# A change to a kernel

A Trainium2 kernel in Tile for eight cores. Each change is traced through the code before it is run; then its result is given, and at the end why.

## The inputs

From the reference program:

~~~python
kernel_name = 'mk_seq_postln_d1_jaxref_r4_5dc73c'
_drawn_inputs = setup_float32
def setup_float32(seed: int=0):
    np.random.seed(seed)
    _w = jnp.asarray
    def _L0_attn_setup():
        import jax, jax.numpy as jnp
        import numpy as np
        B, L, D = (8, 1024, 256)
        key = jax.random.key(0)
        k1, k2, k3, k4, k5 = jax.random.split(key, 5)
        s = 1.0 / np.sqrt(D)
        return {'x': jax.random.normal(k1, (B, L, D), dtype=jnp.float32), 'Wg': jax.random.uniform(k2, (1, D), dtype=jnp.float32, minval=-s, maxval=s), 'bg': jax.random.uniform(k3, (1,), dtype=jnp.float32, minval=-s, maxval=s), 'Wout': jax.random.uniform(k4, (D, D), dtype=jnp.float32, minval=-s, maxval=s), 'bout': jax.random.uniform(k5, (D,), dtype=jnp.float32, minval=-s, maxval=s)}
    _L0_attn_in = _L0_attn_setup()
    def _L0_ffn_setup():
        import jax, jax.numpy as jnp
        import numpy as np
        DIM = 256
        def _reference_tuple_inner(x, W_r, W_k, W_v, mu_r, mu_k):
            B, T, C = x.shape
            x_prev = jnp.concatenate([jnp.zeros((B, 1, C), x.dtype), x[:, :-1, :]], axis=1)
            xr = mu_r * x + (1.0 - mu_r) * x_prev
            xk = mu_k * x + (1.0 - mu_k) * x_prev
            r = jax.nn.sigmoid(jnp.einsum('btc,dc->btd', xr, W_r))
            k = jnp.einsum('btc,dc->btd', xk, W_k)
            k_act = jnp.square(jax.nn.relu(k))
            out = r * jnp.einsum('btc,dc->btd', k_act, W_v)
            new_state = x[:, -1, :]
            return (out, new_state)
        key = jax.random.key(0)
        ks = jax.random.split(key, 6)
        B, T, C = (8, 512, DIM)
        x = jax.random.normal(ks[0], (B, T, C), dtype=jnp.float32)
        s = 1.0 / np.sqrt(C)
        W_r = jax.random.uniform(ks[1], (C, C), jnp.float32, -s, s)
        W_k = jax.random.uniform(ks[2], (C, C), jnp.float32, -s, s)
        W_v = jax.random.uniform(ks[3], (C, C), jnp.float32, -s, s)
        mu_r = jax.random.uniform(ks[4], (C,), jnp.float32)
        mu_k = jax.random.uniform(ks[5], (C,), jnp.float32)
        return {'x': x, 'W_r': W_r, 'W_k': W_k, 'W_v': W_v, 'mu_r': mu_r, 'mu_k': mu_k}
    _L0_ffn_in = _L0_ffn_setup()
    _d = {'L0_attn_x': _L0_attn_in['x'], 'L0_attn_Wg': _L0_attn_in['Wg'], 'L0_attn_bg': _L0_attn_in['bg'], 'L0_attn_Wout': _L0_attn_in['Wout'], 'L0_attn_bout': _L0_attn_in['bout'], 'L0_ffn_W_r': _L0_ffn_in['W_r'], 'L0_ffn_W_k': _L0_ffn_in['W_k'], 'L0_ffn_W_v': _L0_ffn_in['W_v'], 'L0_ffn_mu_r': _L0_ffn_in['mu_r'], 'L0_ffn_mu_k': _L0_ffn_in['mu_k']}
    _x0 = _d['L0_attn_x']
    _d['L0_attn_x'] = jax.random.normal(jax.random.fold_in(jax.random.key(0), 1), (2, 2048, 256), dtype=_x0.dtype)
    del _x0
    return _d
def setup_float32(seed=0):
    import zlib
    import numpy as np
    out = dict(_drawn_inputs(seed))
    spreads = {}
    factors = {'L0_ffn_W_r': 3.084, 'L0_ffn_mu_r': 6.452}
    for name, (base, spread) in spreads.items():
        noise = np.random.default_rng([zlib.crc32(name.encode()), seed]).standard_normal(out[name].shape)
        drawn = base * np.exp(spread * noise) if base else spread * noise
        out[name] = jnp.asarray(drawn.astype(out[name].dtype))
    for name, factor in factors.items():
        out[name] = (out[name] * factor).astype(out[name].dtype)
    return out
def setup_inputs():
    return {k: jnp.asarray(v).astype(jnp.bfloat16) for k, v in setup_float32(0).items()}
~~~

## The kernel

This version passes the check below.

~~~python
from contextlib import ExitStack
from concourse import bass, mybir
from concourse.libnrt import (
    PhysicalAddress,
    get_dma_mask_from_physical,
    logical_to_physical_core_id,
)
from concourse.masks import make_identity
BF = mybir.dt.bfloat16
F32 = mybir.dt.float32
ACT = mybir.ActivationFunctionType
OP = mybir.AluOpType
POOL = mybir.EngineType.Pool
SP = mybir.EngineType.SP
NODE = 128
P = 128
T = 512
C = 256
NT = 4
EPS = 1e-5
N_WARM = 4
def input_shard_spec():
    return {"L0_attn_x": ("core_a", ("core_b", "hbm"), None)}
def _phys(node_id_4):
    return [logical_to_physical_core_id(lg, node_id_4, trn_type="TRN2") for lg in range(NODE)]
def _mask(src, dst, taken, n):
    free = get_dma_mask_from_physical(src, dst) & ~taken
    es = [e for e in range(16) if free >> e & 1][:n]
    assert len(es) == n
    return sum(1 << e for e in es)
def kernel(tc, ins, outs):
    nc = tc.nc
    x = ins["L0_attn_x"]
    out = outs[0]
    n_arms = NODE if _phys(0) == _phys(1) else 4 * NODE
    H = T // 2
    with ExitStack() as es:
        cst = es.enter_context(tc.sbuf_pool(name="cst", bufs=1))
        sb = es.enter_context(tc.sbuf_pool(name="sb", bufs=1))
        wk = es.enter_context(tc.sbuf_pool(name="wk", bufs=8))
        psy = es.enter_context(tc.psum_pool(name="psy", bufs=1))
        ps = es.enter_context(tc.psum_pool(name="ps", bufs=3))
        es.enter_context(
            tc.manual_schedule(
                engines={
                    mybir.EngineType.PE,
                    mybir.EngineType.Activation,
                    mybir.EngineType.DVE,
                    mybir.EngineType.Pool,
                }
            )
        )
        def bank(shape, dt, name, at="r"):
            if at == "r":
                return ps.tile(shape, dt, name=name, tag="r")
            return psy.tile(shape, dt, name=name, tag=at)
        rcvE = sb.tile([3, C], BF, name="rcvE")
        rcvP = sb.tile([3, 2], F32, name="rcvP")
        rcvX = sb.tile([1, C], BF, name="rcvX")
        dumE = sb.tile([1, 3, C], BF, name="dumE")
        dumP = sb.tile([3, 2], F32, name="dumP")
        dumX = sb.tile([1, C], BF, name="dumX")
        gat = [sb.tile([P, 8, C], BF, name=f"gat{j}") for j in range(NT)]
        o = [sb.tile([P, C], BF, name=f"o{j}") for j in range(NT)]
        xn = sb.tile([P, NT, C], BF, name="xn")
        xv = x[0].rearrange("(j p) c -> p j c", p=P)
        for i in range(2):
            nc.sync.dma_start(out=xn[:, 2 * i : 2 * i + 2, :], in_=xv[:, 2 * i : 2 * i + 2, :])
        wg = cst.tile([P, 2], BF, name="wg")
        bg = cst.tile([P, 1], BF, name="bg")
        wnat = {}
        mus = {}
        def load_w(k):
            w = cst.tile([P, 2, C], BF, name="n_" + k)
            nc.sync.dma_start(out=w[:], in_=ins[k].rearrange("(h p) c -> p h c", p=P))
            wnat[k] = w
        def load_mu(k):
            m = cst.tile([P, 2], BF, name="b_" + k)
            nc.sync.dma_start(out=m[:], in_=ins[k].rearrange("(h p) -> p h", p=P))
            mus[k] = m
        load_w("L0_attn_Wout")
        load_w("L0_ffn_W_k")
        bout = cst.tile([1, C], BF, name="bout")
        nc.sync.dma_start(out=bout[:], in_=ins["L0_attn_bout"][None, :])
        load_mu("L0_ffn_mu_k")
        load_mu("L0_ffn_mu_r")
        load_w("L0_ffn_W_r")
        load_w("L0_ffn_W_v")
        warm = cst.tile([P, T], BF, name="warm")
        nc.vector.memset(warm[:], 0.0)
        scr = cst.tile([P, 1], F32, name="scr")
        nc.scalar.activation(scr[:], warm[:, 0:1], ACT.Sigmoid)
        nc.gpsimd.dma_start(out=wg[:], in_=ins["L0_attn_Wg"][0].rearrange("(h p) -> p h", p=P))
        nc.gpsimd.dma_start(out=bg[:], in_=ins["L0_attn_bg"][None, :].broadcast_to([P, 1]))
        imp = cst.tile([P, H], BF, name="imp")
        nc.vector.memset(imp[:, P:H], 0.0)
        make_identity(nc, imp[:, 0:P])
        ident = imp[:, 0:P]
        nc.vector.memset(rcvE[:], 0.0)
        nc.vector.memset(rcvP[:], 1.0)
        nc.vector.memset(rcvX[:], 0.0)
        ones = cst.tile([1, P], BF, name="ones")
        nc.vector.memset(ones[:], 1.0)
        mhalf = cst.tile([P, 2], F32, name="mhalf")
        nc.vector.memset(mhalf[:], -0.5)
        wps = bank([P, T], F32, "wps", "w")
        def warm_pe(t, n, w=T):
            for _ in range(n):
                nc.tensor.matmul(t[:, 0:w], warm[:, 0:P], warm[:, 0:w], start=True, stop=True)
        warm_pe(wps, N_WARM)
        with tc.collective(
            replica_groups=[list(range(8))],
            shared_outs=[t[:] for t in (rcvE, rcvP, rcvX, dumE, dumP, dumX, *gat)],
            sems=3 + NT,
        ) as cc:
            semE, semP, semX = cc.sems[0:3]
            semG = cc.sems[3:]
            def arms(engines):
                for arm in tc.SwitchCoreId(engines, n=n_arms):
                    phys = _phys(arm.node_id_4 & 1)
                    r = arm.logical % 8
                    yield phys, arm.logical - r, r
            def send(phys, src, dst, out_ap, in_ap, sem, mask):
                pa = PhysicalAddress.from_phys(phys[dst])
                cc.remote_dma(out_ap, in_ap, remote_sem=sem, pid=pa.pnc, routing_id=pa.rid, dma_engine_mask=mask)
            xT = sb.tile([P, 2, T], BF, name="xT")
            wgb = cst.tile([P, 2, P], BF, name="wgb")
            fbg = cst.tile([P, 2], F32, name="fbg")
            for h in range(2):
                nc.gpsimd.tensor_copy(wgb[:, h, :], wg[:, h : h + 1].broadcast_to([P, P]))
            nc.gpsimd.tensor_scalar(fbg[:, 1:2], bg[:], -1.0, None, OP.mult)
            nc.gpsimd.tensor_copy(fbg[:, 0:1], bg[:])
            for t in range(2):
                for h in range(2):
                    pt = bank([P, H], BF, f"pt{t}{h}", f"y{2 * t + h}")
                    for i in range(2):
                        nc.tensor.transpose(pt[:, i * P : (i + 1) * P], xn[:, 2 * t + i, h * P : (h + 1) * P], ident)
                    cp = nc.scalar.copy if h == 0 else nc.vector.tensor_copy
                    cp(xT[:, h, t * H : (t + 1) * H], pt[:])
            def w_transpose(k, at="r"):
                pt = bank([P, 2, C], BF, "wpt" + k, at)
                for i in range(2):
                    for q in range(2):
                        nc.tensor.transpose(pt[:, i, q * P : (q + 1) * P], wnat[k][:, q, i * P : (i + 1) * P], ident)
                return pt
            wop = w_transpose("L0_attn_Wout")
            woT = cst.tile([P, 2, C], BF, name="woT")
            nc.vector.tensor_copy(woT[:], wop[:])
            a = sb.tile([P, T], F32, name="a")
            g = sb.tile([P, NT], F32, name="g")
            def gate(t):
                z = bank([P, H], F32, f"z{t}")
                for h in range(2):
                    nc.tensor.matmul(z[:], wgb[:, h, :], xT[:, h, t * H : (t + 1) * H], start=h == 0, stop=h == 1)
                nc.scalar.activation(a[:, t * H : (t + 1) * H], z[:], ACT.Sigmoid, bias=fbg[:, 1:2], scale=-1.0)
            gate(0)
            zc = bank([P, NT], F32, "zc", "w")
            for j in range(NT):
                for h in range(2):
                    nc.tensor.matmul(
                        zc[:, j : j + 1], xT[:, h, j * P : (j + 1) * P], wg[:, h : h + 1], start=h == 0, stop=h == 1
                    )
            nc.scalar.activation(g[:], zc[:], ACT.Sigmoid, bias=fbg[:, 0:1])
            gate(1)
            A = [sb.tile([P, H if j % 2 == 0 else P], BF, name=f"A{j}") for j in range(NT)]
            for j in range(NT):
                lo = j * P
                n = A[j].shape[1]
                nc.vector.tensor_tensor_scan(A[j][:], a[:, lo : lo + n], imp[:, 0:n], 0.0, OP.mult, OP.add)
            xw = sb.tile([P, NT, C], BF, name="xw")
            for j in range(NT):
                xp = bank([P, C], F32, f"xp{j}", "r" if j < 3 else "w")
                for h in range(2):
                    nc.tensor.matmul(xp[:], xT[:, h, j * P : (j + 1) * P], woT[:, h, :], start=h == 0, stop=h == 1)
                nc.scalar.mul(xw[:, j, :], xp[:], g[:, j : j + 1])
            y = [bank([P, C], F32, f"y{j}", f"y{j}") for j in range(NT)]
            def acc(j, lhsT, rhs, start=False):
                nc.tensor.matmul(y[j][:], lhsT, rhs, start=start, stop=True, skip_group_check=True)
            def dec(i, j):
                off = (j - i) * P
                return A[i][:, off : off + P]
            sc = sb.tile([1, 2, 3], BF, name="sc")
            nc.gpsimd.tensor_copy(sc[:, 0, :], a[0:1, 0:1].broadcast_to([1, 3]))
            pa = sb.tile([1, 1], F32, name="pa")
            nc.gpsimd.tensor_tensor(pa[:], a[0:1, 0:1], a[0:1, H : H + 1], OP.mult)
            nc.gpsimd.tensor_tensor(
                sc[:, 1, :], pa[:].broadcast_to([1, 3]), A[0][0:1, H - 1 : H].broadcast_to([1, 3]), OP.mult
            )
            m12 = {}
            for mk in ("L0_ffn_mu_k", "L0_ffn_mu_r"):
                mc = cst.tile([P, 2], F32, name="mc_" + mk)
                md = cst.tile([P, 2], F32, name="md_" + mk)
                nc.gpsimd.tensor_copy(mc[:], mus[mk][:])
                nc.gpsimd.tensor_scalar(md[:], mc[:], -1.0, 1.0, OP.mult, OP.add)
                m12[mk] = (mc, md)
            def resid(j):
                acc(j, ident, xn[:, j, :], start=True)
            ewA = bank([1, C], F32, "ewA")
            nc.tensor.matmul(ewA[:], A[0][:, H - 1 : H], xw[:, 0, :], start=True, stop=False)
            resid(0)
            resid(1)
            nc.tensor.matmul(ewA[:], A[1][:, P - 1 : P], xw[:, 1, :], start=False, stop=True)
            payA = sb.tile([1, C], BF, name="payA")
            nc.vector.tensor_scalar(payA[:], ewA[:], a[0:1, H : H + 1], None, OP.mult)
            bc = bank([3, T], F32, "bc")
            nc.tensor.matmul(bc[:, 0:H], sc[:, 0, :], A[0][0:1, :], start=True, stop=True)
            nc.tensor.matmul(bc[:, H:T], sc[:, 1, :], A[2][0:1, :], start=True, stop=True)
            pp = sb.tile([3, 1], F32, name="pp")
            nc.vector.tensor_copy(pp[:], bc[:, T - 1 : T])
            ew = bank([1, C], F32, "ew")
            nc.tensor.matmul(ew[:], A[2][:, H - 1 : H], xw[:, 2, :], start=True, stop=False)
            nc.tensor.matmul(ew[:], A[3][:, P - 1 : P], xw[:, 3, :], start=False, stop=False)
            wkp = w_transpose("L0_ffn_W_k", "w")
            nc.tensor.matmul(ew[:], A[2][0:1, H - 1 : H], payA[:], start=False, stop=True)
            payE = sb.tile([1, C], BF, name="payE")
            nc.scalar.copy(payE[:], ew[:])
            wrp = w_transpose("L0_ffn_W_r")
            resid(2)
            resid(3)
            for j in (0, 1):
                for i in range(0, j + 1):
                    acc(j, dec(i, j), xw[:, i, :])
            for phys, base, r in arms([POOL]):
                s, me = r % 4, base + r
                b4 = base + r - s
                taken = 0
                for d in (1, 2):
                    dst = b4 + (s + d) % 4
                    m = _mask(phys[me], phys[dst], taken, 1)
                    taken |= m
                    tgt = rcvP if s + d < 4 else dumP
                    if d == 1:
                        send(phys, me, dst, tgt[1:3, 0:1], pp[0:2, :], semP, m)
                    else:
                        send(phys, me, dst, tgt[2:3, 1:2], pp[0:1, :], semP, m)
                for d in (1, 2, 3):
                    dst = b4 + (s + d) % 4
                    m = _mask(phys[me], phys[dst], taken, 1)
                    taken |= m
                    tgt = rcvE[d - 1 : d, :] if s + d < 4 else dumE[0:1, d - 1, :]
                    send(phys, me, dst, tgt, payE[:], semE, m)
            for j in (2, 3):
                for i in range(2, j + 1):
                    acc(j, dec(i, j), xw[:, i, :])
            for j in (2, 3):
                acc(j, A[2][0:1, (j - 2) * P : (j - 1) * P], payA[:])
            for j in range(NT):
                acc(j, ones[:], bout[:])
            wk1 = cst.tile([P, 2, C], BF, name="wk1")
            wk2 = cst.tile([P, 2, C], BF, name="wk2")
            wr1 = cst.tile([P, 2, C], BF, name="wr1")
            wr2 = cst.tile([P, 2, C], BF, name="wr2")
            wvT = cst.tile([P, 2, C], BF, name="wvT")
            for m, w in enumerate((wk1, wk2)):
                for i in range(2):
                    nc.vector.tensor_scalar(w[:, i, :], wkp[:, i, :], m12["L0_ffn_mu_k"][m][:, i : i + 1], None, OP.mult)
            for m, w in enumerate((wr1, wr2)):
                for i in range(2):
                    nc.scalar.mul(w[:, i, :], wrp[:, i, :], m12["L0_ffn_mu_r"][m][:, i : i + 1])
            wvp = w_transpose("L0_ffn_W_v", "w")
            nc.scalar.copy(wvT[:], wvp[:])
            cc.wait_inc(semP, 2, acquire=[rcvP[:], dumP[:]])
            cAc = sb.tile([3, T], BF, name="cAc")
            nc.vector.tensor_scalar(cAc[:], bc[:], rcvP[:, 0:1], rcvP[:, 1:2], OP.mult, OP.mult)
            cc.wait_inc(semE, 3, acquire=[rcvE[:], dumE[:]])
            L = (0, 1, 3, 2)
            for j in L:
                acc(j, cAc[:, j * P : (j + 1) * P], rcvE[:])
            wps2 = bank([P, T], F32, "wps2")
            warm_pe(wps2, 9)
            x1 = sb.tile([P, NT, C], BF, name="x1")
            x1T = sb.tile([P, 2, T + 2], BF, name="x1T")
            st1 = {}
            def stats1(j0, j1):
                mv = wk.tile([P, 2, 2], F32, name="mv1")
                sts = []
                for j in (j0, j1):
                    st = wk.tile([P, 6], F32, name="st")
                    nc.vector.bn_stats(st[:], y[j][:])
                    sts.append(st)
                for n, st in enumerate(sts):
                    nc.vector.bn_aggr(mv[:, n, :], st[:])
                ve = wk.tile([P, 2], F32, name="ve1")
                nc.vector.tensor_scalar(ve[:], mv[:, :, 1], EPS, None, OP.add)
                rs = wk.tile([P, 2], F32, name="rs1")
                nc.gpsimd.tensor_tensor(rs[:], ve[:], mhalf[:], OP.pow)
                mn = wk.tile([P, 1], F32, name="mn1")
                nc.vector.tensor_scalar(mn[:], mv[:, 1, 0:1], -1.0, None, OP.mult)
                nm = wk.tile([P, 1], F32, name="nm1")
                nc.gpsimd.tensor_tensor(nm[:], mn[:], rs[:, 1:2], OP.mult)
                for n, j in enumerate((j0, j1)):
                    st1[j] = (mv[:, n, 0:1], rs[:, n : n + 1], nm[:])
            def norm1(j, act=False):
                m, rs, nm = st1[j]
                if act:
                    nc.scalar.activation(x1[:, j, :], y[j][:], ACT.Identity, bias=nm, scale=rs)
                else:
                    nc.vector.tensor_scalar(x1[:, j, :], y[j][:], m, rs, OP.subtract, OP.mult)
            def tr1(j, cp):
                pt = bank([P, 2, P], BF, "x1pt")
                for h in range(2):
                    nc.tensor.transpose(pt[:, h, :], x1[:, j, h * P : (h + 1) * P], ident)
                cp(x1T[:, :, 2 + j * P : 2 + (j + 1) * P], pt[:])
            def send_x():
                for phys, base, r in arms([POOL]):
                    s, me = r % 4, base + r
                    dst = base + r - s + (s + 1) % 4
                    tgt = rcvX if s < 3 else dumX
                    send(phys, me, dst, tgt[:], x1[P - 1 : P, 3, :], semX, _mask(phys[me], phys[dst], 0, 1))
            def halo():
                cc.wait_inc(semX, 1, acquire=[rcvX[:], dumX[:]])
                hp = bank([P, 2], F32, "hp")
                for h in range(2):
                    nc.tensor.matmul(hp[:, h : h + 1], rcvX[:, h * P : (h + 1) * P], ones[:, 0:1], start=True, stop=True)
                nc.scalar.copy(x1T[:, :, 1:2], hp[:])
            kps, rps, kas, rgs, vps, st2, y2s = {}, {}, {}, {}, {}, {}, {}
            where = {0: ("y0", "y1"), 1: ("y3", "y2"), 2: ("r", "r"), 3: ("y3", "y2")}
            def mm_k(j, parts=(0, 1), kr=(0, 1)):
                srcs = [[x1T[:, h, 2 - p + j * P : 2 - p + (j + 1) * P] for h in range(2)] for p in range(2)]
                if 0 in parts and 0 in kr:
                    kps[j] = bank([P, 2, P], F32, "kp", where[j][0])
                    rps[j] = bank([P, C], F32, "rp", where[j][1])
                def mm(out_, lhsT, rhs, first):
                    nc.tensor.matmul(out_, lhsT, rhs, start=first, stop=True, skip_group_check=True)
                for p in parts if 0 in kr else ():
                    for q in range(2):
                        for h in range(2):
                            w = (wk1, wk2)[p]
                            mm(kps[j][:, q, :], w[:, h, q * P : (q + 1) * P], srcs[p][h], p == 0 and q == 0 and h == 0)
                for p in parts if 1 in kr else ():
                    for h in range(2):
                        mm(rps[j][:], srcs[p][h], (wr1, wr2)[p][:, h, :], p == 0 and h == 0)
            def act_k(j):
                kr = wk.tile([P, 2, P], BF, name="kr")
                ka = wk.tile([P, 2, P], BF, name="ka")
                nc.scalar.activation(kr[:], kps[j][:], ACT.Relu)
                nc.scalar.activation(ka[:], kr[:], ACT.Square)
                kas[j] = ka
            def act_r(j):
                rg = wk.tile([P, C], F32, name="rg")
                nc.scalar.activation(rg[:], rps[j][:], ACT.Sigmoid)
                rgs[j] = rg
            def mm_v(j):
                vp = bank([P, C], F32, "vp", "w" if j in (1, 3) else "r")
                for q in range(2):
                    nc.tensor.matmul(vp[:], kas[j][:, q, :], wvT[:, q, :], start=q == 0, stop=q == 1)
                vps[j] = vp
            def dve_y(j, last=False):
                rv = wk.tile([P, C], BF, name="rv")
                nc.vector.tensor_tensor(rv[:], vps[j][:], rgs[j][:], OP.mult)
                y2 = wk.tile([P, C], BF, name="y2")
                nc.vector.tensor_tensor(y2[:], rv[:], x1[:, j, :], OP.add)
                y2s[j] = y2
                st = wk.tile([P, 6], F32, name="st")
                mv = wk.tile([P, 2], F32, name="mv")
                ve = wk.tile([P, 1], F32, name="ve")
                rs = wk.tile([P, 1], F32, name="rs")
                nc.vector.bn_stats(st[:], y2[:])
                nc.vector.bn_aggr(mv[:], st[:])
                (nc.vector if last else nc.gpsimd).tensor_scalar(ve[:], mv[:, 1:2], EPS, None, OP.add)
                nc.gpsimd.tensor_tensor(rs[:], ve[:], mhalf[:, 0:1], OP.pow)
                nm = None
                if not last:
                    nm = wk.tile([P, 1], F32, name="nm")
                    nc.gpsimd.tensor_tensor(ve[:], mv[:, 0:1], rs[:], OP.mult)
                    nc.gpsimd.tensor_scalar(nm[:], ve[:], -1.0, None, OP.mult)
                st2[j] = (mv, rs, nm)
            def norm2(j):
                mv, rs, nm = st2[j]
                if nm is None:
                    nc.vector.tensor_scalar(o[j][:], y2s[j][:], mv[:, 0:1], rs[:], OP.subtract, OP.mult)
                else:
                    nc.scalar.activation(o[j][:], y2s[j][:], ACT.Identity, bias=nm[:], scale=rs[:])
            incs = {}
            def send_o(j):
                incs[j] = cc.remote_dma_broadcast_einops(
                    gat[j][:], o[j][:], remote_sem=semG[j], repeat="R p f -> S p R f"
                )
            ca, cv = nc.scalar.copy, nc.vector.tensor_copy
            stats1(0, 1)
            stats1(3, 2)
            norm1(0)
            norm1(1, True)
            tr1(0, ca)
            warm_pe(wps2, 2)
            tr1(1, ca)
            norm1(3)
            send_x()
            mm_k(0, (0,))
            norm1(2, True)
            tr1(3, cv)
            mm_k(1, kr=(0,))
            tr1(2, cv)
            mm_k(1, kr=(1,))
            act_k(1)
            act_r(1)
            mm_k(2)
            mm_v(1)
            act_k(2)
            act_r(2)
            dve_y(1)
            mm_k(3)
            mm_v(2)
            halo()
            act_k(3)
            act_r(3)
            dve_y(2)
            mm_k(0, (1,))
            mm_v(3)
            norm2(1)
            send_o(1)
            act_k(0)
            act_r(0)
            dve_y(3)
            mm_v(0)
            norm2(2)
            send_o(2)
            dve_y(0, True)
            norm2(3)
            send_o(3)
            norm2(0)
            send_o(0)
            outv = out.rearrange("b (s j p) c -> j p (b s) c", s=4, j=NT, p=P)
            for j in (1, 2, 3, 0):
                cc.wait_inc(semG[j], incs[j], acquire=[gat[j][:]])
            for phys, base, r in arms([SP]):
                if r == 0:
                    for j in (1, 2, 3, 0):
                        nc.sync.dma_start(out=outv[j], in_=gat[j][:])
~~~

## The check

Each version is built for the chip and then run in the instruction-level simulator with its race detector on. The run must end, and the outputs must be finite and agree with the reference within bounds. A version can fail by a data race, a semaphore race, a deadlock, NaN or inf, wrong values, a read of memory that it has not written, or a refusal by the build. The simulator fills memory that was never written with NaN and refuses most reads of bytes that still belong to an earlier tile. Tile gives a tile its slot at its first write; tiles of one tag take their slots in the order in which the code first writes them, while other ready work may be reordered; a deadlock over slots is found when the kernel is built. The race detector takes semaphore waits and drains, with what follows from them, as order. Queue order serves between TensorE's matmuls and transposes, except in the row-tile case below; on another engine it does not order a compute instruction's write after an earlier compute instruction's read, whatever the distance. It also counts as data races, when nothing orders them, two engines on one PSUM bank and 32-partition quadrant, reads included; two matmuls from different row tiles of one tiling mode into one bank and quadrant; and two Pool instructions in which different Q7 cores both read or both write the same 16 partitions, the cores being counted from each operand's start partition. A wait on an engine's compute instruction covers its earlier compute instructions. Most reads of SBUF or PSUM bytes last written under another tensor's name are refused, padding included.

## Change 1, to the kernel above

~~~diff
--- before.py
+++ after.py
@@ -54,7 +54,7 @@
             if at == "r":
                 return ps.tile(shape, dt, name=name, tag="r")
             return psy.tile(shape, dt, name=name, tag=at)
-        rcvE = sb.tile([3, C], BF, name="rcvE")
+        rcvE = sb.tile([4, C], BF, name="rcvE")
         rcvP = sb.tile([3, 2], F32, name="rcvP")
         rcvX = sb.tile([1, C], BF, name="rcvX")
         dumE = sb.tile([1, 3, C], BF, name="dumE")
@@ -80,8 +80,6 @@
             mus[k] = m
         load_w("L0_attn_Wout")
         load_w("L0_ffn_W_k")
-        bout = cst.tile([1, C], BF, name="bout")
-        nc.sync.dma_start(out=bout[:], in_=ins["L0_attn_bout"][None, :])
         load_mu("L0_ffn_mu_k")
         load_mu("L0_ffn_mu_r")
         load_w("L0_ffn_W_r")
@@ -101,6 +99,8 @@
         nc.vector.memset(rcvX[:], 0.0)
         ones = cst.tile([1, P], BF, name="ones")
         nc.vector.memset(ones[:], 1.0)
+        cAc = sb.tile([4, T], BF, name="cAc")
+        nc.vector.memset(cAc[:], 1.0)
         mhalf = cst.tile([P, 2], F32, name="mhalf")
         nc.vector.memset(mhalf[:], -0.5)
         wps = bank([P, T], F32, "wps", "w")
@@ -111,7 +111,7 @@
         with tc.collective(
             replica_groups=[list(range(8))],
             shared_outs=[t[:] for t in (rcvE, rcvP, rcvX, dumE, dumP, dumX, *gat)],
-            sems=3 + NT,
+            sems=4 + NT,
         ) as cc:
             semE, semP, semX = cc.sems[0:3]
             semG = cc.sems[3:]
@@ -123,6 +123,7 @@
             def send(phys, src, dst, out_ap, in_ap, sem, mask):
                 pa = PhysicalAddress.from_phys(phys[dst])
                 cc.remote_dma(out_ap, in_ap, remote_sem=sem, pid=pa.pnc, routing_id=pa.rid, dma_engine_mask=mask)
+            nc.sync.dma_start(out=rcvE[3:4, :], in_=ins["L0_attn_bout"][None, :])
             xT = sb.tile([P, 2, T], BF, name="xT")
             wgb = cst.tile([P, 2, P], BF, name="wgb")
             fbg = cst.tile([P, 2], F32, name="fbg")
@@ -195,10 +196,12 @@
                 m12[mk] = (mc, md)
             def resid(j):
                 acc(j, ident, xn[:, j, :], start=True)
+            resid(0)
+            resid(1)
             ewA = bank([1, C], F32, "ewA")
             nc.tensor.matmul(ewA[:], A[0][:, H - 1 : H], xw[:, 0, :], start=True, stop=False)
-            resid(0)
-            resid(1)
+            acc(0, dec(0, 0), xw[:, 0, :])
+            acc(1, dec(0, 1), xw[:, 0, :])
             nc.tensor.matmul(ewA[:], A[1][:, P - 1 : P], xw[:, 1, :], start=False, stop=True)
             payA = sb.tile([1, C], BF, name="payA")
             nc.vector.tensor_scalar(payA[:], ewA[:], a[0:1, H : H + 1], None, OP.mult)
@@ -211,15 +214,13 @@
             nc.tensor.matmul(ew[:], A[2][:, H - 1 : H], xw[:, 2, :], start=True, stop=False)
             nc.tensor.matmul(ew[:], A[3][:, P - 1 : P], xw[:, 3, :], start=False, stop=False)
             wkp = w_transpose("L0_ffn_W_k", "w")
+            acc(1, dec(1, 1), xw[:, 1, :])
             nc.tensor.matmul(ew[:], A[2][0:1, H - 1 : H], payA[:], start=False, stop=True)
             payE = sb.tile([1, C], BF, name="payE")
             nc.scalar.copy(payE[:], ew[:])
             wrp = w_transpose("L0_ffn_W_r")
             resid(2)
             resid(3)
-            for j in (0, 1):
-                for i in range(0, j + 1):
-                    acc(j, dec(i, j), xw[:, i, :])
             for phys, base, r in arms([POOL]):
                 s, me = r % 4, base + r
                 b4 = base + r - s
@@ -244,52 +245,45 @@
                     acc(j, dec(i, j), xw[:, i, :])
             for j in (2, 3):
                 acc(j, A[2][0:1, (j - 2) * P : (j - 1) * P], payA[:])
-            for j in range(NT):
-                acc(j, ones[:], bout[:])
             wk1 = cst.tile([P, 2, C], BF, name="wk1")
             wk2 = cst.tile([P, 2, C], BF, name="wk2")
             wr1 = cst.tile([P, 2, C], BF, name="wr1")
             wr2 = cst.tile([P, 2, C], BF, name="wr2")
             wvT = cst.tile([P, 2, C], BF, name="wvT")
-            for m, w in enumerate((wk1, wk2)):
-                for i in range(2):
-                    nc.vector.tensor_scalar(w[:, i, :], wkp[:, i, :], m12["L0_ffn_mu_k"][m][:, i : i + 1], None, OP.mult)
+            for i in range(2):
+                nc.vector.tensor_scalar(wk1[:, i, :], wkp[:, i, :], m12["L0_ffn_mu_k"][0][:, i : i + 1], None, OP.mult)
+            for i in range(2):
+                nc.scalar.mul(wk2[:, i, :], wkp[:, i, :], m12["L0_ffn_mu_k"][1][:, i : i + 1])
             for m, w in enumerate((wr1, wr2)):
                 for i in range(2):
                     nc.scalar.mul(w[:, i, :], wrp[:, i, :], m12["L0_ffn_mu_r"][m][:, i : i + 1])
+            cc.wait_inc(semP, 2, acquire=[rcvP[:], dumP[:]])
+            nc.vector.tensor_scalar(cAc[0:3, :], bc[:], rcvP[:, 0:1], rcvP[:, 1:2], OP.mult, OP.mult)
+            cc.wait_inc(semE, 3, acquire=[rcvE[:], dumE[:]])
+            for j in (0, 1, 3, 2):
+                acc(j, cAc[:, j * P : (j + 1) * P], rcvE[:])
             wvp = w_transpose("L0_ffn_W_v", "w")
             nc.scalar.copy(wvT[:], wvp[:])
-            cc.wait_inc(semP, 2, acquire=[rcvP[:], dumP[:]])
-            cAc = sb.tile([3, T], BF, name="cAc")
-            nc.vector.tensor_scalar(cAc[:], bc[:], rcvP[:, 0:1], rcvP[:, 1:2], OP.mult, OP.mult)
-            cc.wait_inc(semE, 3, acquire=[rcvE[:], dumE[:]])
-            L = (0, 1, 3, 2)
-            for j in L:
-                acc(j, cAc[:, j * P : (j + 1) * P], rcvE[:])
             wps2 = bank([P, T], F32, "wps2")
-            warm_pe(wps2, 9)
+            warm_pe(wps2, 7)
             x1 = sb.tile([P, NT, C], BF, name="x1")
             x1T = sb.tile([P, 2, T + 2], BF, name="x1T")
             st1 = {}
-            def stats1(j0, j1):
-                mv = wk.tile([P, 2, 2], F32, name="mv1")
-                sts = []
-                for j in (j0, j1):
-                    st = wk.tile([P, 6], F32, name="st")
-                    nc.vector.bn_stats(st[:], y[j][:])
-                    sts.append(st)
-                for n, st in enumerate(sts):
-                    nc.vector.bn_aggr(mv[:, n, :], st[:])
-                ve = wk.tile([P, 2], F32, name="ve1")
-                nc.vector.tensor_scalar(ve[:], mv[:, :, 1], EPS, None, OP.add)
-                rs = wk.tile([P, 2], F32, name="rs1")
-                nc.gpsimd.tensor_tensor(rs[:], ve[:], mhalf[:], OP.pow)
-                mn = wk.tile([P, 1], F32, name="mn1")
-                nc.vector.tensor_scalar(mn[:], mv[:, 1, 0:1], -1.0, None, OP.mult)
-                nm = wk.tile([P, 1], F32, name="nm1")
-                nc.gpsimd.tensor_tensor(nm[:], mn[:], rs[:, 1:2], OP.mult)
-                for n, j in enumerate((j0, j1)):
-                    st1[j] = (mv[:, n, 0:1], rs[:, n : n + 1], nm[:])
+            def stats1(j, act=False):
+                st = wk.tile([P, 6], F32, name="st")
+                mv = wk.tile([P, 2], F32, name="mv")
+                ve = wk.tile([P, 1], F32, name="ve")
+                rs = wk.tile([P, 1], F32, name="rs")
+                nm = wk.tile([P, 1], F32, name="nm")
+                nc.vector.bn_stats(st[:], y[j][:])
+                nc.vector.bn_aggr(mv[:], st[:])
+                nc.vector.tensor_scalar(ve[:], mv[:, 1:2], EPS, None, OP.add)
+                nc.gpsimd.tensor_tensor(rs[:], ve[:], mhalf[:, 0:1], OP.pow)
+                if act:
+                    mn = wk.tile([P, 1], F32, name="mn")
+                    nc.vector.tensor_scalar(mn[:], mv[:, 0:1], -1.0, None, OP.mult)
+                    nc.gpsimd.tensor_tensor(nm[:], mn[:], rs[:], OP.mult)
+                st1[j] = (mv[:, 0:1], rs[:], nm[:])
             def norm1(j, act=False):
                 m, rs, nm = st1[j]
                 if act:
@@ -312,7 +306,7 @@
                 hp = bank([P, 2], F32, "hp")
                 for h in range(2):
                     nc.tensor.matmul(hp[:, h : h + 1], rcvX[:, h * P : (h + 1) * P], ones[:, 0:1], start=True, stop=True)
-                nc.scalar.copy(x1T[:, :, 1:2], hp[:])
+                nc.vector.tensor_copy(x1T[:, :, 1:2], hp[:])
             kps, rps, kas, rgs, vps, st2, y2s = {}, {}, {}, {}, {}, {}, {}
             where = {0: ("y0", "y1"), 1: ("y3", "y2"), 2: ("r", "r"), 3: ("y3", "y2")}
             def mm_k(j, parts=(0, 1), kr=(0, 1)):
@@ -330,6 +324,12 @@
                 for p in parts if 1 in kr else ():
                     for h in range(2):
                         mm(rps[j][:], srcs[p][h], (wr1, wr2)[p][:, h, :], p == 0 and h == 0)
+            def dve_k(j):
+                kr = wk.tile([P, 2, P], BF, name="kr")
+                ka = wk.tile([P, 2, P], BF, name="ka")
+                nc.scalar.activation(kr[:], kps[j][:], ACT.Relu)
+                nc.vector.tensor_tensor(ka[:], kr[:], kr[:], OP.mult)
+                kas[j] = ka
             def act_k(j):
                 kr = wk.tile([P, 2, P], BF, name="kr")
                 ka = wk.tile([P, 2, P], BF, name="ka")
@@ -345,85 +345,93 @@
                 for q in range(2):
                     nc.tensor.matmul(vp[:], kas[j][:, q, :], wvT[:, q, :], start=q == 0, stop=q == 1)
                 vps[j] = vp
-            def dve_y(j, last=False):
+            def dve_y1(j):
                 rv = wk.tile([P, C], BF, name="rv")
                 nc.vector.tensor_tensor(rv[:], vps[j][:], rgs[j][:], OP.mult)
+                y2s[j] = rv
+            def dve_y2(j):
                 y2 = wk.tile([P, C], BF, name="y2")
-                nc.vector.tensor_tensor(y2[:], rv[:], x1[:, j, :], OP.add)
+                nc.vector.tensor_tensor(y2[:], y2s[j][:], x1[:, j, :], OP.add)
                 y2s[j] = y2
                 st = wk.tile([P, 6], F32, name="st")
+                nc.vector.bn_stats(st[:], y2[:])
+                st2[j] = st
+            def dve_y3(j, eng, last=False):
                 mv = wk.tile([P, 2], F32, name="mv")
                 ve = wk.tile([P, 1], F32, name="ve")
                 rs = wk.tile([P, 1], F32, name="rs")
-                nc.vector.bn_stats(st[:], y2[:])
-                nc.vector.bn_aggr(mv[:], st[:])
+                nc.vector.bn_aggr(mv[:], st2[j][:])
                 (nc.vector if last else nc.gpsimd).tensor_scalar(ve[:], mv[:, 1:2], EPS, None, OP.add)
                 nc.gpsimd.tensor_tensor(rs[:], ve[:], mhalf[:, 0:1], OP.pow)
-                nm = None
-                if not last:
-                    nm = wk.tile([P, 1], F32, name="nm")
-                    nc.gpsimd.tensor_tensor(ve[:], mv[:, 0:1], rs[:], OP.mult)
-                    nc.gpsimd.tensor_scalar(nm[:], ve[:], -1.0, None, OP.mult)
-                st2[j] = (mv, rs, nm)
-            def norm2(j):
-                mv, rs, nm = st2[j]
-                if nm is None:
-                    nc.vector.tensor_scalar(o[j][:], y2s[j][:], mv[:, 0:1], rs[:], OP.subtract, OP.mult)
-                else:
-                    nc.scalar.activation(o[j][:], y2s[j][:], ACT.Identity, bias=nm[:], scale=rs[:])
-            incs = {}
-            def send_o(j):
-                incs[j] = cc.remote_dma_broadcast_einops(
-                    gat[j][:], o[j][:], remote_sem=semG[j], repeat="R p f -> S p R f"
-                )
+                eng.tensor_scalar(o[j][:], y2s[j][:], mv[:, 0:1], rs[:], OP.subtract, OP.mult)
+            PIECES = {1: (semG[1], 0, P), 2: (semG[2], 0, P), 3: (semG[3], 0, P)}
+            TAIL = ((semG[0], 0, P // 2), (semG[4], P // 2, P))
+            def send_o(*pieces):
+                for phys, base, r in arms([POOL]):
+                    me = base + r
+                    if r:
+                        for j, (sem, lo, hi) in pieces:
+                            send(
+                                phys, me, base, gat[j][lo:hi, r, :], o[j][lo:hi, :], sem,
+                                get_dma_mask_from_physical(phys[me], phys[base]),
+                            )
             ca, cv = nc.scalar.copy, nc.vector.tensor_copy
-            stats1(0, 1)
-            stats1(3, 2)
+            stats1(0)
+            stats1(1, True)
             norm1(0)
+            tr1(0, ca)
             norm1(1, True)
-            tr1(0, ca)
-            warm_pe(wps2, 2)
+            stats1(3)
             tr1(1, ca)
+            stats1(2, True)
             norm1(3)
-            send_x()
             mm_k(0, (0,))
             norm1(2, True)
             tr1(3, cv)
+            send_x()
             mm_k(1, kr=(0,))
-            tr1(2, cv)
+            tr1(2, ca)
+            dve_k(1)
             mm_k(1, kr=(1,))
-            act_k(1)
             act_r(1)
-            mm_k(2)
+            mm_k(2, kr=(0,))
+            act_k(2)
             mm_v(1)
-            act_k(2)
+            mm_k(2, kr=(1,))
+            dve_y1(1)
             act_r(2)
-            dve_y(1)
-            mm_k(3)
+            dve_y2(1)
+            halo()
+            mm_k(3, kr=(0,))
+            act_k(3)
             mm_v(2)
-            halo()
-            act_k(3)
+            mm_k(3, kr=(1,))
+            dve_y1(2)
             act_r(3)
-            dve_y(2)
-            mm_k(0, (1,))
+            dve_y3(1, nc.gpsimd)
+            send_o((1, PIECES[1]))
+            dve_y2(2)
+            mm_k(0, (1,), kr=(0,))
+            act_k(0)
             mm_v(3)
-            norm2(1)
-            send_o(1)
-            act_k(0)
+            mm_k(0, (1,), kr=(1,))
+            dve_y1(3)
             act_r(0)
-            dve_y(3)
+            dve_y3(2, nc.gpsimd)
+            send_o((2, PIECES[2]))
+            dve_y2(3)
             mm_v(0)
-            norm2(2)
-            send_o(2)
-            dve_y(0, True)
-            norm2(3)
-            send_o(3)
-            norm2(0)
-            send_o(0)
+            dve_y1(0)
+            dve_y3(3, nc.gpsimd)
+            dve_y2(0)
+            dve_y3(0, nc.vector, True)
+            send_o((3, PIECES[3]), (0, TAIL[0]), (0, TAIL[1]))
             outv = out.rearrange("b (s j p) c -> j p (b s) c", s=4, j=NT, p=P)
-            for j in (1, 2, 3, 0):
-                cc.wait_inc(semG[j], incs[j], acquire=[gat[j][:]])
-            for phys, base, r in arms([SP]):
+            for phys, base, r in arms([POOL, SP]):
                 if r == 0:
+                    total = sum(get_dma_mask_from_physical(phys[base + q], phys[base]).bit_count() for q in range(1, 8))
                     for j in (1, 2, 3, 0):
-                        nc.sync.dma_start(out=outv[j], in_=gat[j][:])
+                        nc.sync.dma_start(out=outv[j, :, 0, :], in_=o[j][:])
+                        for sem, lo, hi in (PIECES[j],) if j else TAIL:
+                            cc.wait_inc(sem, total, acquire=[gat[j][lo:hi]])
+                            nc.sync.dma_start(out=outv[j, lo:hi, 1:8, :], in_=gat[j][lo:hi, 1:8, :])
~~~

### Trace

1. Hunks in order.
 - `rcvE` grows from 3 to 4 partitions. The `bout` tile and its load go.
 - `cAc` becomes `[4, T]`, allocated early and memset to 1.0.
 - `sems` goes from `3 + NT` to `4 + NT`. A DMA puts bout into `rcvE[3:4, :]`.
 - `resid(0)`, `resid(1)` and the accumulations for j = 0, 1 move between the `ewA`/`ew` matmuls. The `ones`×`bout` matmuls go.
 - `wk2` is scaled on ScalarE. `wvp` (tag "w") moves after the `cAc` accumulations. The warm count is 7.
 - `stats1` takes one tile of rows. The halo copy moves to VectorE. `dve_k` is new.
 - `dve_y` splits into three parts. `norm2` goes, and GpSimd writes `o[1..3]`.
 - `send_o` becomes point-to-point to `base`. The final wait and store move into one switch over POOL and SP.

2. Does bout enter each y exactly once? `nc.vector.memset(cAc[:], 1.0)` writes rows 0..3, and `cAc[0:3, :]` is then overwritten, so row 3 stays 1.0. The matmul `acc(j, cAc[:, j * P : (j + 1) * P], rcvE[:])` contracts K = 4, and row 3 contributes 1·bout. The j values are 0, 1, 3, 2, once each. Operands of the new tensor_scalar are `bc` [3,T] in PSUM and two fp32 pointer scalars on 3 partitions, with a 3-row output. Only one tensor comes from PSUM, which is legal.

3. Who writes `rcvE` row 3, and in what order? The VectorE memset covers all four rows, then the sync DMA writes row 3 under the same tile, so dependency tracking orders the two. Remote sends target `rcvE[d - 1 : d, :]` with d = 1, 2, 3, that is rows 0..2, disjoint from row 3. The matmul reads the tile after both the DMA and `cc.wait_inc(semE, 3, acquire=[rcvE[:], dumE[:]])`. The local write lies inside the collective, but no remote write shares its bytes.

4. y accumulation. For j = 0 the order is resid (start=True), then dec(0,0). For j = 1 it is resid, dec(0,1) = A[0][:,128:256], then dec(1,1) = A[1][:,0:128]. For j = 2, 3 nothing changes except the bout term. `A[0]` has 256 columns, so the slice fits. Each y has its own bank, so the start flag of one clears nothing of another, and the `ewA` and `ew` groups sit in "r" banks.

5. `wkp` is now read by two engines: VectorE for `wk1`, ScalarE for `wk2`. Does a read against a read collide? The Trainium skill's PSUM page counts two reads of one bank and quadrant by different engines as a collision, so order is needed. Tile serializes any same-bank pair of two engines within a tensor, and `wkp` is one tensor, so the ScalarE reads follow the VectorE ones. The `y[1]` and `y[2]` banks are read by bn_stats on VectorE and by ScalarE in norm1, with a data path between them through `rs` and `nm`.

6. Slots of tag "w": wps, zc, xp3, wkp, wvp, vp1, vp3. `wvp` needs `wk1` and `wk2` finished, both written earlier. The accumulations standing before it on TensorE need `cAc`, which needs semP, and those sends precede. vp1 needs the `wvT` copy. vp3 needs `dve_y1(1)`, written before `mm_v(3)`.

7. Slots of tag "r", three banks, from ewA on: ewA, bc, ew, wrp, wps2, x1pt for 0, 1, 3, 2, then kp2, rp2, hp, vp2, vp0. If the slots were taken in rotation, wrp would follow ewA (read by `payA`) and wps2 would follow bc (read by `cAc`); rp2 would follow x1pt3, hp x1pt2, vp2 kp2 (Relu in `act_k(2)`), and vp0 rp2 (`act_r(2)`). Every releasing read is written before the needing write, so no cycle forms.

8. Reuse of y tags. `mm_k(0, (0,))` takes y0 and y1 after norm1(0) and norm1(1). `mm_k(1, kr=(0,))` takes y3 after norm1(3), and y2 is first written at kr=(1,), after norm1(2). `mm_k(3, ...)` needs `dve_k(1)` and `act_r(1)`, both earlier. The late `mm_k(0, (1,), kr=...)` has first=False everywhere and adds onto bits set by part 0, with no other user of y0 or y1 between.

9. Halo: x1T column 1 is read only by p = 1, j = 0, in `mm_k(0, (1,), ...)`, after `halo()`. `send_x()` precedes it in the code and waits for norm1(3), not for `halo()`, so core s waits on core s−1 with s = 3 going to `dumX`, and no core ring waits on itself. The copy takes `hp` [P,2] into [P,2,1]. The counts agree; whether the builder minds the rank is not shown, though the ScalarE form had the same pair.

10. wk pool, bufs = 8. `st`, `mv`, `ve` and `rs` are each allocated 4 + 4 = 8 times, always with one shape. `kr` and `ka` are allocated 4 times each. `nm` for j = 0 and 3 is never written, and is read only where `act` is true, so for j = 1, 2, where `stats1(1, True)` and `stats1(2, True)` wrote it.

11. `o[j]` on GpSimd: `y2s[j]` is bf16 in SBUF, `mv` and `rs` are both fp32 pointers, and all start at partition 0. No PSUM operand is involved. `rs` comes from a GpSimd pow on the same partitions, hence the same Q7 core. For j = 0 VectorE does it, and Tile orders the send after it.

12. Semaphore counts. `semG = cc.sems[3:]` has 8 − 3 = 5 entries, so `semG[4]` exists. A one-engine mask gave +1 per send: semP waits 2 for two sends, semE waits 3 for three. A full mask of n engines then gives n, and `total` sums `bit_count()` over q = 1..7 with the same source and destination as the send. Each piece has its own semaphore, so a full count can only come from all seven senders of that piece. Only r == 0 waits and only r != 0 sends, so nothing is left over.

13. Output: `outv[j, :, 0, :]` comes from local `o[j]`, and slots 1..7 come from `gat[j][lo:hi, 1:8, :]`. Sender r writes `gat[j][lo:hi, r, :]`, r = 1..7. Slot 0 of `gat` is never written and never read. For j = 0, rows 0..63 and 64..127 together cover 128. The acquire over `gat[j][lo:hi]` precedes each DMA. DRAM ranges are disjoint.

14. The last switch names POOL and SP, so whichever of these carries the wait has the branch. How `wait_inc` accounts for waits in alternative arms is not printed. Neither is whether a multi-engine send raises the semaphore exactly by its mask count when rows number 64; the one-engine sends are consistent with it.

15. Weighing: no fault was found. The riskiest new access is the store from `gat` inside the arm, closed by `cc.wait_inc(sem, total, acquire=[gat[j][lo:hi]])`. The next is the two-engine read of `wkp`, closed by Tile's bank ordering. What remains is builder behaviour around waits in arms, where a fault would be a hang or a refusal. The forecast is a pass.

Verdict before the run: it passes the check (chance of passing: 76 in 100).

### Result

The version passed the check.

## Why change 1 passed

A near version was refused by the build:

~~~text
AssertionError: scalar_tensor_tensor: in0 and in1 cannot both be in PSUM; an instruction reads at most one non-scalar input from PSUM (copy one to SBUF first)
~~~

From that version to this one:

~~~diff
--- before.py
+++ after.py
@@ -326,8 +326,8 @@
                         mm(rps[j][:], srcs[p][h], (wr1, wr2)[p][:, h, :], p == 0 and h == 0)
             def dve_k(j):
+                kr = wk.tile([P, 2, P], BF, name="kr")
                 ka = wk.tile([P, 2, P], BF, name="ka")
-                nc.vector.scalar_tensor_tensor(
-                    out=ka[:], in0=kps[j][:], scalar=0.0, in1=kps[j][:], op0=OP.max, op1=OP.mult
-                )
+                nc.scalar.activation(kr[:], kps[j][:], ACT.Relu)
+                nc.vector.tensor_tensor(ka[:], kr[:], kr[:], OP.mult)
                 kas[j] = ka
             def act_k(j):
~~~

The easiest break was the new `dve_k`, which must square a ReLU whose input `kps[j]` lies in a PSUM bank. In this version ScalarE reads that bank once, `nc.scalar.activation(kr[:], kps[j][:], ACT.Relu)`, and writes `kr`, a `wk` tile in SBUF. VectorE then runs `nc.vector.tensor_tensor(ka[:], kr[:], kr[:], OP.mult)`, with both inputs in SBUF.

The near version differs only here. It gave one `scalar_tensor_tensor` both `in0=kps[j][:]` and `in1=kps[j][:]`, and the build refused it: in0 and in1 "cannot both be in PSUM". The rule is in the message, and the Trainium skill's PSUM page agrees: a VectorE instruction takes at most one tensor input from PSUM. Naming the same tile twice does not help. The page adds that trn2 reads the second input as zeros without an error, so without the builder's check the product would likely be zero (not run).

The new stores keep their order another way. `cc.wait_inc(sem, total, acquire=[gat[j][lo:hi]])` executes nothing itself, also inside an arm, but the DMA that reads `gat[j][lo:hi, 1:8, :]` must wait for the announced count.

The trace in hindsight. The forecast was right, but no step opened `dve_k`'s operands: step 2 applied the one-PSUM-input rule only to `cAc`, and step 8 named `dve_k(1)` only for bank reuse. One statement in step 1 is false. Step 1: "`resid(0)`, `resid(1)` and the accumulations for j = 0, 1 move between the `ewA`/`ew` matmuls"; the two resids now stand before the first `ewA` matmul, and only the accumulations lie between. Step 14's "whichever of these carries the wait has the branch" holds, though `wait_inc` itself only declares a count: the reading DMA on `nc.sync`, which is SP, waits, and SP has the branch. Step 12's full-mask increment rested on inference from one-engine sends, and step 14 left arms and 64-row pieces open; the pass settles those for this checker only.

To carry over. When a change gives a VectorE instruction a PSUM tile as input, count its tensor inputs that lie in PSUM; the same tile named as in0 and in1 counts twice, and one must first reach SBUF.
